# A change to a kernel

A Trainium2 kernel in Tile. Each change is traced through the code before it is run; then its result is given, and at the end why.

## The reference

~~~python
import numpy as np
import jax
import jax.numpy as jnp
def _softmax(x, axis=-1):
    return jax.nn.softmax(x, axis=axis)
def _gelu(x):
    return jax.nn.gelu(x, approximate=True)
def _silu(x):
    return jax.nn.silu(x)
def _sigmoid(x):
    return jax.nn.sigmoid(x)
def _layernorm(x, axis=-1, eps=1e-05):
    m = jnp.mean(x, axis=axis, keepdims=True)
    v = jnp.var(x, axis=axis, keepdims=True)
    return (x - m) / jnp.sqrt(v + eps)
def _scatter_add(tgt, idx, src, axis=0):
    return tgt.at[idx].add(src)
def _segment_sum(src, seg, n):
    return jax.ops.segment_sum(src, seg, n)
kernel_name = 'mk_gnn_preln_d1_gnn_r8_4bba0d'
def setup_inputs(seed: int=0):
    np.random.seed(seed)
    _w = jnp.asarray
    def _rec_inputs():
        import jax
        import jax.numpy as jnp
        _gk = jax.random.key(seed)
        x = -0.000202 + 1 * jax.random.normal(jax.random.fold_in(_gk, 1), (12500, 128), jnp.float32)
        src = jax.random.randint(jax.random.fold_in(_gk, 2), (400000,), 0, 12500, jnp.int32)
        dst = jnp.minimum((12500 * jax.random.uniform(jax.random.fold_in(_gk, 3), (400000,)) ** 2.0).astype(jnp.int32), 99999)
        _o = jnp.argsort(dst, stable=True)
        src = src[_o]
        dst = dst[_o]
        edge_attr_20 = jax.random.uniform(jax.random.fold_in(_gk, 12), (400000, 20), jnp.float32, 0.0, 1)
        edge_weight = jax.random.uniform(jax.random.fold_in(_gk, 13), (400000,), jnp.float32, 0.0, 0.999998)
        return (x, src, dst, edge_attr_20, edge_weight)
    x, src, dst, edge_attr_20, edge_weight = _rec_inputs()
    def _L0_gnn_setup():
        import jax, jax.numpy as jnp
        import numpy as np
        from jax.scipy.special import erf
        N_NODES = 6250
        N_EDGES = 100000
        N_BASIS = 128
        N_RBF = 20
        N_FILT = 128
        def smu(x, alpha=0.01, mu=2.5):
            return ((1 + alpha) * x + (1 - alpha) * x * erf(mu * (1 - alpha) * x)) / 2
        key = jax.random.key(seed)
        ks = jax.random.split(key, 16)
        x = jax.random.normal(ks[0], (N_NODES, N_BASIS), dtype=jnp.float32)
        f_ij = jax.random.uniform(ks[1], (N_EDGES, N_RBF), dtype=jnp.float32)
        rcut_ij = jax.random.uniform(ks[2], (N_EDGES,), dtype=jnp.float32)
        idx_i = jnp.sort(jax.random.randint(ks[3], (N_EDGES,), 0, N_NODES))
        idx_j = jax.random.randint(ks[4], (N_EDGES,), 0, N_NODES)
        s = lambda n: 1.0 / np.sqrt(n)
        W_in2f = jax.random.normal(ks[5], (N_FILT, N_BASIS), dtype=jnp.float32) * s(N_BASIS)
        W_f1 = jax.random.normal(ks[6], (N_FILT, N_RBF), dtype=jnp.float32) * s(N_RBF)
        b_f1 = jnp.zeros((N_FILT,), jnp.float32)
        W_f2 = jax.random.normal(ks[7], (N_FILT, N_FILT), dtype=jnp.float32) * s(N_FILT)
        b_f2 = jnp.zeros((N_FILT,), jnp.float32)
        W_o1 = jax.random.normal(ks[8], (N_BASIS, N_FILT), dtype=jnp.float32) * s(N_FILT)
        b_o1 = jnp.zeros((N_BASIS,), jnp.float32)
        W_o2 = jax.random.normal(ks[9], (N_BASIS, N_BASIS), dtype=jnp.float32) * s(N_BASIS)
        b_o2 = jnp.zeros((N_BASIS,), jnp.float32)
        return dict(x=x, f_ij=f_ij, rcut_ij=rcut_ij, idx_i=idx_i, idx_j=idx_j, W_in2f=W_in2f, W_f1=W_f1, b_f1=b_f1, W_f2=W_f2, b_f2=b_f2, W_o1=W_o1, b_o1=b_o1, W_o2=W_o2, b_o2=b_o2)
    _L0_gnn_all = _L0_gnn_setup()
    _L0_gnn_in = {k: v for k, v in _L0_gnn_all.items() if k in ('W_in2f', 'W_f1', 'b_f1', 'W_f2', 'b_f2', 'W_o1', 'b_o1', 'W_o2', 'b_o2')}
    del _L0_gnn_all
    return {'x': x, 'src': src, 'dst': dst, 'edge_attr_20': edge_attr_20, 'edge_weight': edge_weight, 'L0_gnn_W_in2f': _L0_gnn_in['W_in2f'], 'L0_gnn_W_f1': _L0_gnn_in['W_f1'], 'L0_gnn_b_f1': _L0_gnn_in['b_f1'], 'L0_gnn_W_f2': _L0_gnn_in['W_f2'], 'L0_gnn_b_f2': _L0_gnn_in['b_f2'], 'L0_gnn_W_o1': _L0_gnn_in['W_o1'], 'L0_gnn_b_o1': _L0_gnn_in['b_o1'], 'L0_gnn_W_o2': _L0_gnn_in['W_o2'], 'L0_gnn_b_o2': _L0_gnn_in['b_o2']}
def reference(x, src, dst, edge_attr_20, edge_weight, L0_gnn_W_in2f, L0_gnn_W_f1, L0_gnn_b_f1, L0_gnn_W_f2, L0_gnn_b_f2, L0_gnn_W_o1, L0_gnn_b_o1, L0_gnn_W_o2, L0_gnn_b_o2):
    import jax
    import jax.numpy as jnp
    def _L0_gnn_ref(x, f_ij, rcut_ij, idx_i, idx_j, W_in2f, W_f1, b_f1, W_f2, b_f2, W_o1, b_o1, W_o2, b_o2):
        import jax, jax.numpy as jnp
        import numpy as np
        from jax.scipy.special import erf
        N_NODES = 6250
        N_EDGES = 100000
        N_BASIS = 128
        N_RBF = 20
        N_FILT = 128
        def smu(x, alpha=0.01, mu=2.5):
            return ((1 + alpha) * x + (1 - alpha) * x * erf(mu * (1 - alpha) * x)) / 2
        h = x @ W_in2f.T
        Wij = smu(f_ij @ W_f1.T + b_f1) @ W_f2.T + b_f2
        Wij = Wij * rcut_ij[:, None]
        x_ij = h[idx_j] * Wij
        agg = jax.ops.segment_sum(x_ij, idx_i, num_segments=h.shape[0])
        out = smu(agg @ W_o1.T + b_o1) @ W_o2.T + b_o2
        return out
    h = jnp.maximum(_layernorm(x, axis=-1), 0.0)
    x = x + _L0_gnn_ref(h, edge_attr_20, edge_weight, src, dst, L0_gnn_W_in2f, L0_gnn_W_f1, L0_gnn_b_f1, L0_gnn_W_f2, L0_gnn_b_f2, L0_gnn_W_o1, L0_gnn_b_o1, L0_gnn_W_o2, L0_gnn_b_o2)
    return x
_drawn_inputs = setup_inputs
def setup_inputs(seed=0):
    import zlib
    import numpy as np
    out = dict(_drawn_inputs(seed))
    spreads = {'L0_gnn_b_f1': (0.0, 0.1),
     'L0_gnn_b_f2': (0.0, 0.1),
     'L0_gnn_b_o1': (0.0, 0.1),
     'L0_gnn_b_o2': (0.0, 0.1)}
    factors = {}
    for name, (base, spread) in spreads.items():
        noise = np.random.default_rng([zlib.crc32(name.encode()), seed]).standard_normal(out[name].shape)
        drawn = base * np.exp(spread * noise) if base else spread * noise
        out[name] = jnp.asarray(drawn.astype(out[name].dtype))
    for name, factor in factors.items():
        out[name] = (out[name] * factor).astype(out[name].dtype)
    return out
~~~

## The kernel

This version passes the check below. Parts that the changes do not touch are left out, as marked.

~~~python
import math
from contextlib import ExitStack
import concourse.bass as bass
import concourse.tile as tile
from concourse import mybir
from concourse._compat import with_exitstack
from concourse.masks import make_identity
F32 = mybir.dt.float32
BF = mybir.dt.bfloat16
I32 = mybir.dt.int32
F16 = mybir.dt.float16
U8 = mybir.dt.uint8
# ... lines 13 to 16 left out
PSUM = bass.MemoryType.PSUM
P = 128
EPS = 1e-5
ALPHA, MU = 0.01, 2.5
ZS = MU * (1.0 - ALPHA) * math.sqrt(2.0)
GC = (1.0 - ALPHA) / ZS
LIN = ALPHA / GC
SUP = 8
# ... lines 25 to 35 stand in the diff
SIGMA = 4.6
ROW = P + 1
BIG = 2047.0
ZP = 128
ROUND = 12582912.0
NOBIN_ROW = float(1 << 17)
# ... lines 42 to 61 left out
):
    nc = tc.nc
    N, D = x.shape
    R, E = f_t.shape
    NT = E // P
# ... lines 67 to 73 left out
    sups = chunks(NT, SUP)
    NS = len(sups)
    PER = SUP // GRP
    NG = (NT + GRP - 1) // GRP
# ... lines 78 to 85 left out
    EPOCHS = len(eps_of)
    CAP, ZMIN = [], []
    for a, n in eps_of:
        last_groups = UNPAIRED / (SUP // GRP)
        paired = n - last_groups if 0 < len(CAP) < len(eps_of) - 1 else 0
        if not CAP:
            paired = max(0, n - last_groups - FIRST_PAIRED / (SUP // GRP))
        late_one = len(CAP) >= len(eps_of) - SENT_LAST
        every = LATE_OF[1] / LATE_OF[0] if late_one else EVERY[len(CAP)]
        if late_one and paired:
            paired = n - LATE_FREE / (SUP // GRP)
        mean = (n + WIDER * paired / every) * SUP * P * P / N
        dev = SIGMA * math.sqrt((n + 2 * WIDER * paired / every) * SUP * P * P / N)
        CAP.append(math.ceil((mean + dev) / P) * P)
        ZMIN.append(max(0, math.floor((n * SUP * P * P / N - dev) / ZP) * ZP) if len(ZMIN) < BUFS else 0)
# ... lines 101 to 104 left out
    assert all(NB * c + P + max(CAP) + 2 * int(BIG) < NOBIN_ROW and c < BIG - 1 for c in CAP)
    const = ctx.enter_context(tc.tile_pool(name="const", bufs=1))
    dram = ctx.enter_context(tc.tile_pool(name="dram", bufs=1, space=bass.MemoryType.DRAM))
    HEAD = 4
    h_dram = dram.tile([N + P, 3 * D], BF, name="h_dram")
# ... lines 110 to 116 stand in the diff
    tab = dram.tile([N + P, D], F32, name="tab")
    NEWS = 20
    BATCH = 6
    STACK = 6 * R
    w_parts = dram.tile([2 * (STACK + 3), P], BF, name="w_parts")
    f_parts = dram.tile([STACK * (NS - NEWS), SUP * P], BF, name="f_parts")
# ... lines 123 to 132 left out
    def rows_in_thirds():
        nc.vector.tensor_scalar(prow, pcol, float(WIN), -float(WIN), op0=ALU.is_ge, op1=ALU.mult)
        nc.vector.tensor_add(prow, prow, pcol)
        nc.vector.tensor_scalar(late, pcol, float(2 * WIN), -float(WIN), op0=ALU.is_ge, op1=ALU.mult)
        nc.vector.tensor_add(prow, prow, late)
        nc.vector.tensor_scalar(nrow, prow, -1.0, None, op0=ALU.mult)
# ... lines 139 to 148 left out
    def early_constants():
# ... lines 150 to 152 left out
        nc.vector.tensor_scalar(lift, ident, BIG, None, op0=ALU.mult)
        nc.vector.scalar_tensor_tensor(tri, irow, pcol, lift, op0=ALU.is_gt, op1=ALU.add)
        nc.vector.tensor_scalar(pneg, pcol, -1.0, None, op0=ALU.mult)
        nc.vector.memset(bad, 0.0)
# ... lines 157 to 159 left out
    bad = const.tile([P, 5 + 2 * EPOCHS], F32, name="bad")
    lh = const.tile([P, 2, NC], F32, name="lh")
    EARLY = eps_of[-SENT_LAST][0]
    kept_tile = EARLY * SUP
    ix_kept = const.tile([P, NT - kept_tile], I32, name="ix_kept")
    kept_rows = dram.tile([P, NT - kept_tile, ROW], F32, name="kept_rows")
    assert NB <= 256
    hi_w, lo_w = [const.tile([P, -(-NT // 4) * 4], U8, name=name) for name in ("hi_b", "lo_b")]
    hi_b, lo_b = hi_w[:, 0:NT], lo_w[:, 0:NT]
# ... lines 169 to 177 left out
    mark = const.tile([P, GRP], F32, name="mark")
# ... lines 179 to 184 left out
    shift = const.tile([P, 1], F32, name="shift")
# ... lines 186 to 217 left out
    def rows_of_h(b, n, xn, xt, left, hs, psum):
# ... lines 219 to 222 left out
        def normed():
            for j in range(n):
                nc.scalar.activation(xn[:, j], x_sb[:, b + j, :], AF.Identity, scale=rstd[:, b + j:b + j + 1],
                                     bias=down[:, b + j:b + j + 1])
# ... lines 227 to 239 left out
        def first_copy():
            nc.scalar.activation(hs[:, :n, 0, :], kept[0][:, :n], AF.Copy)
        def first_rest():
            nc.vector.tensor_sub(left[:, :n], kept[0][:, :n], hs[:, :n, 0, :])
        def second_copy():
            nc.scalar.activation(hs[:, :n, 1, :], left[:, :n], AF.Copy)
# ... lines 246 to 251 left out
        def written():
            for to in (h_dram, h_head)[:1 + (b < HEAD)]:
                nc.sync.dma_start(to[b * P:(b + n) * P, :].rearrange("(b p) d -> p b d", p=P),
                                  hs[:, :n].rearrange("p n k d -> p n (k d)"))
        kept = [None]
# ... lines 257 to 274 left out
    def half(unit, po, ge):
        w = width(unit)
        nc.tensor.matmul(po[:, :w], w_o1, agg[:, unit[0] * P:unit[0] * P + w], start=True, stop=True)
        nc.scalar.activation(ge[:, :w], po[:, :w], AF.Gelu, scale=ZS / LIN, bias=bz)
    def bent(unit, po, ge, sm):
        w = width(unit)
        nc.vector.tensor_add(sm[:, :w], po[:, :w], ge[:, :w])
# ... lines 282 to 285 left out
    def stored(unit, py, xr, ys, queue):
        b, n, rows = unit
        nc.vector.tensor_add(ys[:rows, :n], py[:rows, :n], xr[:rows, :n, :])
        if rows == P:
            queue.dma_start(bin_rows(out, b, n), ys[:, :n])
        else:
            queue.dma_start(out[b * P:N, :], ys[:rows, 0])
# ... lines 293 to 299 stand in the diff
        marks = ps1.tile([P, GRP * P], F32, name="irow_ps")
        irow_ps = marks[:, 0:P]
        bins_ps = marks[:, (GRP - 1) * P:(GRP - 1) * P + NB // 2]
        mark_at = (0, P, 2 * P, P)
        NF = 3
        fbufs = [ld.tile([P, SUP * P], F32, name=f"f{i}", bufs=1) for i in range(NF)]
        def fill(i, engine):
            engine.memset(fbufs[i], 1.0)
        FEW = 10 * SUP
        def parts_tile():
            return edge.tile([P, GRP, 3, D], BF, name="hs")
# ... lines 311 to 313 left out
        def bank(name):
            banks.append(banks.pop(0))
            return ps1.tile([P, GRP, P], F32, name=banks[-1])
        def whole_bins(to, sf, si):
            nc.vector.tensor_copy(sf, si)
            rounded(to, sf, si.bitcast(F32))
        def rounded(to, sf, between):
            nc.vector.tensor_scalar(between, sf, 1.0 / P, -(P - 1) / (2.0 * P), op0=ALU.mult, op1=ALU.add)
            nc.vector.tensor_scalar(between, between, ROUND, None, op0=ALU.add)
            nc.vector.tensor_scalar(to, between, -ROUND, None, op0=ALU.add)
        def head_of(c, bank=bank):
            a, n = c * CH, min(CH, NT - c * CH)
            s0, m = a // GRP, (n + GRP - 1) // GRP
            rw = rowp.tile([P, ROWS, ROW], F32, name="rw").rearrange("p q r -> p (q r)")
# ... lines 328 to 332 left out
            kept = [None]
# ... lines 334 to 346 left out
            def spread():
                pb = kept[0] = bank("pb")
# ... lines 349 to 405 left out
        nc.scalar.activation(irow_ps, irow, AF.Copy)
# ... lines 407 to 409 left out
        nc.gpsimd.dma_start(h_dram[NB * P:N + P, :], zero[:N + P - NB * P, 0:3 * D // 2].bitcast(BF))
# ... lines 411 to 429 left out
        groups = [(t0 + a, g) for t0, nt in sups for a, g in chunks(nt, GRP)]
        flow, rest_of = [], list(range(EARLY, NS))
        start, gap = eps_of[1][0], (eps_of[5][0] - eps_of[1][0]) // (NS - EARLY)
        for s in range(EARLY):
            flow.append(s)
            if s >= start and (s - start) % gap == gap - 1 and rest_of:
                flow.append(rest_of.pop(0))
        flow += rest_of
        place_of = {s: i for i, s in enumerate(flow)}
        seq = [s * PER + i for s in flow for i in range(PER) if s * PER + i < NG]
        def at(p):
            return seq[p] if p < len(seq) else NG
# ... lines 442 to 446 left out
        paired, host, wanting, since_pair = {}, {}, [], 0
        ends_of = [(a + n) * PER - 1 for a, n in eps_of]
        for p, g in enumerate(seq):
            if g // PER >= EARLY:
                continue
# ... lines 452 to 458 stand in the diff
            elif wanting and p >= wanting[0][0] + 5:
                host[g] = wanting.pop(0)[1]
                assert k == epoch[host[g] // PER]
        assert not wanting
        LATE_END = eps_of[-1][0] * PER - 1
        late_pairs = [g for g in range(EARLY * PER + 2, LATE_END - 3) if (g - EARLY * PER) % LATE_OF[1] >= LATE_OF[1] - LATE_OF[0]]
        pair_no = {g: i for i, g in enumerate(list(paired) + late_pairs)}
# ... lines 466 to 471 left out
        assert len(late_pairs) * GRP <= NB
        late_keys = mv.rearrange("p b s -> p (b s)")[:, NB:NB + len(late_pairs) * GRP].rearrange("p (g j) -> p g j", j=GRP)
        so_end = const.tile([P, NB], F16, name="so_end")
        def load(s):
            if s >= NS:
                return
            t0, nt = sups[s]
            e0, n = t0 * P, nt * P
            if place_of[s] >= NEWS:
                i = place_of[s] - NEWS
                whole = fbufs[(NEWS + i // 2) % NF].bitcast(BF)
                if i % 2 == 0 and i < 2 * NF:
                    nc.vector.memset(whole[96:P, :], 1.0)
                fb = whole[:, i % 2 * SUP * P:(i % 2 + 1) * SUP * P]
# ... lines 486 to 496 left out
        def targets(s):
            t0, nt = sups[s]
            e0, n = t0 * P, nt * P
            rb = ld.tile([P, SUP * P], U8, name="rbc", bufs=3)
            nc.sync.dma_start(rb[:, :n], rel_dram[:, e0:e0 + n].to_broadcast([P, n]))
            loaded[s] += (rb,)
            if s < FEW // SUP:
# ... lines 504 to 506 left out
        def window(s):
            hw = ld.tile([P, PER, D], BF, name="hw")
# ... lines 509 to 515 left out
        def pick_part(g):
# ... lines 517 to 520 left out
                onehot[s] = edge.tile([P, SUP * P], BF, name="oh", bufs=3)
            o, n = i * GRP * P, groups[g][1] * P
            oh = onehot[s][:, o:o + n]
# ... lines 524 to 539 left out
        def double(s, engine):
# ... lines 541 to 543 left out
            to = doubled[s] = cnt.tile([P, SUP, 2], F16, name="ed")
# ... lines 545 to 562 left out
            return cnt.tile([P, GRP * P], F32, name="hic", bufs=2)
        def places_of_counts(g, n):
            kept = s_of(g) >= EARLY
# ... lines 566 to 617 left out
        def count(g):
# ... lines 619 to 641 left out
            if g + 1 == BY:
# ... lines 643 to 646 left out
                nc.vector.tensor_scalar(bad[:, 3:4], mm[:, 0:1], float(ZMIN[0]), None, op0=ALU.is_gt)
            if (g + 1 in first or g + 1 == NG) and g != LATE_END:
                limits_of(epoch[g // PER], after)
        def limits_of(k, after):
# ... lines 651 to 656 left out
                nc.vector.tensor_scalar(bad[:, i:i + 1], mm[:, 0:1], float(CAP[k]), None, op0=ALU.is_gt)
                nc.vector.tensor_scalar(bad[:, i + 1:i + 2], mm[:, 1:2], float(ZMIN[k]), None, op0=ALU.is_lt)
        def read(g):
            if g >= NG:
                return
            n = groups[g][1] + (g in host)
            pc, sl = counts.pop(g)
            nc.vector.tensor_reduce(sl[:, :n], pc[:, :n], op=ALU.max, axis=AX.X)
            slots[g] = sl
        def number(g):
# ... lines 667 to 669 left out
            t0, hic = begins[k]
            if s_of(g) < EARLY:
                ix = cnt.tile([P, GRP + 1], I32, name="ix", bufs=12)
            else:
                ix = ix_kept[:, t - kept_tile:t - kept_tile + n]
            sl = slots.pop(g)
            taken[g] = ix
            if g in pair_no:
                key = cnt.tile([P, GRP], F32, name="key") if g in paired else late_keys[:, late_pairs.index(g)]
                nc.vector.scalar_tensor_tensor(key, sl[:, :n], BIG + CAP[k] - 2, hic[:, t - t0:t - t0 + n],
                                               op0=ALU.min, op1=ALU.add)
                keys_of[g] = key
                if g not in paired:
                    nc.scalar.activation(ix[:, :2], key[:, :2], AF.Copy)
                return
            nc.vector.scalar_tensor_tensor(ix[:, :n], sl[:, :n], BIG + CAP[k] - 1, hic[:, t - t0:t - t0 + n],
                                           op0=ALU.min, op1=ALU.add)
# ... lines 687 to 693 stand in the diff
                nc.tensor.transpose(kt[:, j * P:(j + 1) * P], keys_of[g][:, j:j + 1].to_broadcast([P, P]), ident)
            matched[g] = kt
        def match(g):
            kt, key = matched[g], keys_of.pop(g)
            pp = edge.tile([P, 6 * P], F32, name="mt", bufs=2)
            for i in range(2):
                nc.vector.scalar_tensor_tensor(pp[:, i * 2 * P:(i + 1) * 2 * P].rearrange("p (j e) -> p j e", j=2),
                                               kt[:, :2 * P].rearrange("p (j e) -> p j e", j=2), key[:, 2 + i:3 + i],
                                               onesb.unsqueeze(1).to_broadcast([P, 2, P]),
                                               op0=ALU.is_equal, op1=ALU.mult, accum_out=met_of(g, i))
            matched[g] = (kt, pp)
        def rank_left(g):
            kt = matched[g][0]
# ... lines 707 to 709 left out
        def place_left(g):
            kt, pp = matched[g]
            at_ = cnt.tile([P, 2], F32, name="at")
            nc.vector.tensor_tensor(at_, spot, kt[:, 2 * P:2 * P + 2], op=ALU.subtract)
            nc.vector.tensor_tensor(pp[:, 4 * P:].rearrange("p (j e) -> p j e", j=2),
                                    irow_ps.unsqueeze(1).to_broadcast([P, 2, P]),
                                    at_.unsqueeze(2).to_broadcast([P, 2, P]), op=ALU.is_equal)
        left_at = {}
        def number_left(g):
# ... lines 719 to 731 stand in the diff
        def late_left(g):
            i = late_pairs.index(g) % LATE_LEFTS
            if len(late_lefts) <= i // 3:
                late_lefts.append(edge.tile([P, GRP * P], F32, name="ge"))
            o = i % 3 * (ROW + 1)
            return late_lefts[i // 3][:, o:o + ROW + 1]
        LATE_LEFTS = 6
        def take_pairs(g):
            po, ms, k = matched.pop(g), mixed[g], epoch[s_of(g)]
            lt = cnt.tile([P, ROW + 1], F32, name="lt", bufs=6) if g in paired else late_left(g)
# ... lines 742 to 748 stand in the diff
        def new(g):
            return place_of[s_of(g)] >= NEWS
        def by_edge(g):
            return new(g) and s_of(g) < EARLY
        def hide(g):
# ... lines 754 to 758 left out
            pu_names.append(pu_names.pop(0))
            nc.tensor.matmul(pu[:, :n], w1s if new(g) else w_f1, loaded[g // PER][0][:, o:o + n], start=True, stop=True)
            units_of[g] = pu
        def bend(g):
# ... lines 763 to 765 left out
            ge = edge.tile([P, GRP * P], F32, name="ge")
            nc.scalar.activation(ge[:, :n], units_of[g][:, :n], AF.Gelu, scale=ZS)
            hidden[g] = ge
        def smooth(g):
            if g >= NG:
                return
            if new(g):
                units_of.pop(g)
                return
            n = groups[g][1] * P
            sm = edge.tile([P, GRP * P], F32, name="sm", bufs=3)
            nc.vector.scalar_tensor_tensor(sm[:, :n], units_of.pop(g)[:, :n], LIN, hidden[g][:, :n],
                                           op0=ALU.mult, op1=ALU.add)
            hidden[g] = sm
        rows_of = {}
        def gather(g):
# ... lines 782 to 785 left out
            oh, hw = onehot[g // PER], loaded[g // PER][2]
            ph = ps1.tile([P, GRP * P], F32, name="ph")
            if by_edge(g):
                for j in range(groups[g][1]):
                    a = o + j * P
                    nc.tensor.matmul(ph[:, j * P:(j + 1) * P], oh[:3 * WIN, a:a + P], hw[:3 * WIN, g % PER, :],
# ... lines 792 to 794 left out
            if g // PER < FEW // SUP:
                for q in range(3):
                    nc.tensor.matmul(ph[:, :n], hw[:, q * D:(q + 1) * D], oh[:, o:o + n], start=(q == 0), stop=(q == 2))
            else:
                nc.tensor.matmul(ph[:, :n], hw[:3 * WIN, g % PER, :], oh[:3 * WIN, o:o + n], start=True, stop=True)
            rows_of[g] = ph
        def take(g):
# ... lines 802 to 804 left out
            hg = edge.tile([P, GRP * P], F32, name="hg")
            if by_edge(g):
                t = groups[g][0]
                for j in range(groups[g][1]):
                    nc.scalar.activation(hg[:, j * P:(j + 1) * P], rows_of[g][:, j * P:(j + 1) * P], AF.Copy,
                                         scale=w_sb[:, t + j:t + j + 1])
                rows_of[g] = hg
                return
            nc.scalar.activation(hg[:, :n], rows_of[g][:, :n], AF.Copy)
            rows_of[g] = hg
        pws = {}
        def weigh(g):
# ... lines 817 to 819 left out
            pw = ps1.tile([P, GRP * P], F32, name="pw")
            pws[g] = pw
            if not new(g):
                nc.tensor.matmul(pw[:, :n], w_f2, hidden.pop(g)[:, :n], start=True, stop=True)
                return
            ge, fb, o = hidden.pop(g), loaded[g // PER][0], g % PER * GRP * P
            if not by_edge(g):
                nc.tensor.matmul(pw[:, :n], w_f2, ge[:, :n], start=True, stop=False)
                nc.tensor.matmul(pw[:, :n], wls, fb[:, o:o + n], start=False, stop=True)
                return
            for a in range(0, n, P):
                nc.tensor.matmul(pw[:, a:a + P], ge[:, a:a + P], w_f2, start=(a == 0), stop=False, skip_group_check=True)
            for a in range(0, n, P):
# ... lines 833 to 863 stand in the diff
                mixed[g] = ms
                return
            mt = edge.tile([P, 6 * P], F32, name="mt", bufs=2)[:, :GRP * P]
            if new(g):
                nc.vector.tensor_tensor(mt[:, :n], pws.pop(g)[:, :n], rows_of.pop(g)[:, :n], op=ALU.mult)
                mixed[g] = mt
                return
            nc.vector.scalar_tensor_tensor(mt[:, :n], pws.pop(g)[:, :n], b2, rows_of.pop(g)[:, :n],
                                           op0=ALU.add, op1=ALU.mult)
            mixed[g] = mt
        def turn(g):
# ... lines 875 to 878 left out
            mt = mixed.pop(g)
            for j in range(n):
                if s_of(g) < EARLY:
                    nc.tensor.transpose(pt[:, j, :], mt[:, j * P:(j + 1) * P], ident)
                else:
                    nc.tensor.matmul(pt[:, j, :], mt[:, j * P:(j + 1) * P], w_o1, start=True, stop=True)
            mixed[g] = pt
        def send(g):
            if by_edge(g):
# ... lines 888 to 894 stand in the diff
                nc.scalar.activation(ms[:, j, 0:P], pt[:, j], AF.Copy, scale=w_sb[:, t + j:t + j + 1])
            if s_of(g) >= EARLY:
                nc.scalar.dma_start(kept_rows[:, t - kept_tile:t - kept_tile + n, :], ms[:, :n, :])
                return
            scatter(g, ms)
        def places_in(g, ms):
            t, n = groups[g]
            m = epoch[s_of(g)] // BUFS
            if m:
                nc.scalar.activation(ms[:, :n, P], lo_b[:, t:t + n], AF.Identity, bias=mark[:, m:m + 1])
            else:
                nc.scalar.activation(ms[:, :n, P], lo_b[:, t:t + n], AF.Copy)
        def scatter(g, ms):
# ... lines 908 to 919 stand in the diff
                k = epoch[g // PER]
                i = nc.gpsimd.indirect_dma_start(
                    out=(wide if g in host or g in pair_no else bufs)[k][:, :],
                    out_offset=bass.IndirectOffsetOnAxis(ap=ix, axis=0), in_=rows, in_offset=None)
                apart(i, f"slots{k}", f"slots{k}")
                if g < BY:
                    apart(i, "cleared", "filled")
# ... lines 927 to 934 left out
        def behind(k, c, n):
            i = order_of[k].index(c) + n
            return order_of[k][i] if i < len(order_of[k]) else None
        def fetch(k, c):
# ... lines 939 to 942 left out
            rw = rowp.tile([P, ROWS, ROW], F32, name="rw")
# ... lines 944 to 986 left out
        def fold():
            dst = plain.pop(0)
            w = dst.shape[1]
            po = ps1.tile([P, GRP * P], F32, name=("pu", "ph")[len(folded) % 2])
# ... lines 991 to 1022 left out
        LEFT = 24
        def few_places():
            nc.vector.scalar_tensor_tensor(lo_b[:, 0:FEW], hi_b[:, 0:FEW], -float(P), ssf, op0=ALU.mult, op1=ALU.add)
        def other_starts():
            m = tiles_of(0)
            nc.vector.tensor_scalar(begins[0][1][:, FEW:m], hi_b[:, FEW:m], float(CAP[0]), -BIG, op0=ALU.mult, op1=ALU.add)
# ... lines 1029 to 1038 left out
        def single_bank(name):
            return ps1.tile([P, GRP, P], F32, name=name)
        onehot[0] = edge.tile([P, SUP * P], BF, name="oh", bufs=3)
        loaded[0] = (fbufs[0], None, h_first.rearrange("p b k d -> p (b k d)"))
        pu, pw, ph, pt = [ps1.tile([P, GRP * P], F32, name=name) for name in ("pu", "pw", "ph", "pt")]
# ... lines 1044 to 1050 stand in the diff
            0, 1, *[rw[:, j * GRP:(j + 1) * GRP, 0:P] for j in range(3)], h_first,
            lambda name: {"pt": pt, "ph": ph}[name].rearrange("p (j e) -> p j e", j=GRP))
        spin = bank("pb")
        def idle(n):
            for _ in range(n):
# ... lines 1056 to 1060 left out
        def smooth_cut(o, w):
            nc.vector.scalar_tensor_tensor(sm[:, o:o + w], pu[:, o:o + w], LIN, ge[:, o:o + w], op0=ALU.mult, op1=ALU.add)
# ... lines 1063 to 1065 left out
        def take_cut(o, w):
            nc.scalar.activation(hg[:, o:o + w], ph[:, o:o + w], AF.Copy)
        def weigh_cut(o, w):
            nc.tensor.matmul(pw[:, o:o + w], w_f2, sm[:, o:o + w], start=True, stop=True)
        def mix_cut(o, w):
            nc.vector.scalar_tensor_tensor(mt[:, o:o + w], pw[:, o:o + w], b2, hg[:, o:o + w], op0=ALU.add, op1=ALU.mult)
        def turn_tile(j):
            nc.tensor.transpose(pt[:, j * P:(j + 1) * P], mt[:, j * P:(j + 1) * P], ident)
        def send_tile(j, ix):
            nc.scalar.activation(ms[:, j, 0:P], pt[:, j * P:(j + 1) * P], AF.Copy, scale=w_sb[:, j:j + 1])
            scatter_tile(0, ms, ix, j)
# ... lines 1077 to 1079 left out
        stats(edge, 0)
        nc.scalar.activation(rstd[:, 0:1], mv[:, 0:1, 1], AF.Sqrt, bias=eps)
# ... lines 1082 to 1085 left out
        for b in range(1, HEAD):
            stats(edge, b)
        nc.tensor.transpose(pw[:FEW, 0:P], dsf, ident)
        spread_tiles(0, pb0, 0, 1)
        turned()
        nc.scalar.activation(few, pw[:FEW, 0:P], AF.Copy)
# ... lines 1092 to 1096 left out
        nc.scalar.activation(rstd[:, 1:HEAD], mv[:, 1:HEAD, 1], AF.Sqrt, bias=eps)
# ... lines 1098 to 1109 left out
        nc.scalar.activation(w_f2, w_f2, AF.Copy, scale=GC)
# ... lines 1111 to 1345 left out
        HALF = SUP * P // 2
        def splitting(s0, c, h, early_one):
# ... lines 1348 to 1372 left out
            def kept_away():
                to = f_parts[(s0 - NEWS) * STACK:(s0 - NEWS + c) * STACK, h * HALF:(h + 1) * HALF]
                to = to.rearrange("(r x) e -> r x e", x=6)
# ... lines 1376 to 1482 left out
        assert not todo and by_edge(seq[-1])
        pu_names[:] = ["pu"]
        wanted = units
        def homes():
# ... lines 1487 to 1497 left out
            for name in ("hg", "sm", "hg", "sm", "sm"):
                yield edge.tile([P, GRP * P], F32, name=name, bufs=3 if name == "sm" else 2)
            yield zero[:, 0:GRP * P]
            yield edge.tile([P, 6 * P], F32, name="mt", bufs=2)[:, :GRP * P]
# ... lines 1502 to 1508 left out
        def biased(n):
            if 0 <= n < len(wanted):
                with_bias(*rows_got[n], nc.vector)
        back = {}
# ... lines 1513 to 1532 stand in the diff
            for a, b, at_ in ((0, n, met), (n, len(pair_no), more_met)):
                by_pair = at_[:, :2 * (b - a)].rearrange("p (g i) -> p g i", i=2)
                for i in range(2):
                    nc.tensor.matmul(few_met[:, a:b], ones_h, by_pair[:, :, i], start=(i == 0), stop=(i == 1))
# ... lines 1537 to 1543 stand in the diff
            nc.vector.tensor_scalar(bad[:, 0:1], ends[:, 0:1], 0.0, None, op0=ALU.is_lt)
            nc.vector.tensor_scalar(bad[:, 1:2], ends[:, 1:2], float(WIN - 1), None, op0=ALU.is_gt)
            bs = const.tile([P, 1], F32, name="bs")
            nc.vector.tensor_reduce(bs, bad, op=ALU.add, axis=AX.X)
            pn = ps1.tile([P, GRP * P], F32, name="pc")[:, 0:1]
# ... lines 1549 to 1552 left out
        since, of_left, ranks = [so_end], {}, {}
        def count_left(g):
            i = late_pairs.index(g)
            so = rings[1][:, i % 8]
            rows_of_bins(epoch[s_of(g)])
            nc.vector.scalar_tensor_tensor(so, bin_row, left_of[g][1], since[0], op0=ALU.is_equal, op1=ALU.add)
# ... lines 1559 to 1563 left out
        def place_of_left(g):
            k = epoch[s_of(g)]
            pc, sl = of_left.pop(g)
            nc.vector.tensor_reduce(sl[:, 0:1], pc[:, 0], op=ALU.max, axis=AX.X)
            ix = ranks[g] = cnt.tile([P, GRP + 1], I32, name="ix", bufs=12)
            nc.vector.scalar_tensor_tensor(ix[:, 0:1], sl[:, 0:1], BIG + CAP[k] - 1, left_of[g][1],
                                           op0=ALU.min, op1=ALU.add)
        g1 = EARLY * PER
# ... lines 1572 to 1576 left out
        for g in range(g1, NG):
            k = chores(g)
            refill(g + AHEAD_OF)
            if g + 2 in late_pairs:
                spread_keys(g + 2)
                match(g + 2)
            if g + 1 in late_pairs:
                permute(g + 1)
# ... lines 1585 to 1591 stand in the diff
                place_left(g + 2)
            if g - 1 in late_pairs:
                place_of_left(g - 1)
            if g in late_pairs:
                number_left(g)
# ... lines 1597 to 1613 left out
                latest[name] = rowp.tile(shape, F32, name=name, **({"bufs": 2} if name == "se" else {}))
            return latest[name][:, i % 3 * GRP:i % 3 * GRP + units[i][1]]
        def fetch_unit(i):
            if i < len(units):
                b, n, _ = units[i]
                rw = thirds["rw"][i] = third("rw", i, [P, ROWS, ROW])
# ... lines 1620 to 1628 left out
        def summed_up(i):
            n, rw, se = units[i][1], thirds["rw"].pop(i), thirds["se"].pop(i)
# ... lines 1631 to 1635 left out
        def bend_unit(i):
            w = width(units[i])
            ge = edge.tile([P, GRP * P], F32, name="ge")
            nc.scalar.activation(ge[:, :w], part_of(units[i]), AF.Gelu, scale=ZS / LIN, bias=bz)
            sm = bent_of[i] = edge.tile([P, SUP * P], BF, name="oh", bufs=3).bitcast(F32)
            engine = nc.gpsimd if units[i][1] == GRP else nc.vector
            engine.tensor_add(sm[:, :w], part_of(units[i]), ge[:, :w])
        def rest_unit(i):
            if 0 <= i < len(units):
                out_of[i] = ps1.tile([P, GRP, P], F32, name=("pu", "ph", "pw", "pt")[i % 4])
                rest(units[i], bent_of.pop(i), out_of[i])
        def store_unit(i):
            if not 0 <= i < len(units):
# ... lines 1649 to 1655 stand in the diff
                nc.gpsimd.tensor_add(ys, ys, xr)
                nc.sync.dma_start(bin_rows(out, b, n), ys)
            else:
                stored(unit, py, xr, ys, nc.sync)
        for i in range(4 * 3):
# ... lines 1661 to 1679 left out
    with tc.If(flag > 0):
        with tc.tile_pool(name="gl", bufs=1) as gl, tc.tile_pool(name="gps", bufs=1, space=PSUM) as gps:
# ... lines 1682 to 1688 left out
            nc.vector.tensor_scalar(drop, pcol, float(N), None, op0=ALU.add)
            before = gl.tile([P, P], F32, name="before")
            nc.vector.tensor_scalar(before, irow, pcol, None, op0=ALU.is_lt)
            fb = gl.tile([R + 1, P], F32, name="gfb")
            nc.vector.memset(fb, 1.0)
            with tc.For_i(0, NT, 1) as t:
# ... lines 1695 to 1701 left out
                h3 = gl.tile([P, 3 * D], BF, name="gh3")
# ... lines 1703 to 1705 left out
                hg = gl.tile([P, D], F32, name="ghg")
# ... lines 1707 to 1726 left out
                pw = gps.tile([P, P], F32, name="gpw")
                nc.tensor.matmul(pw, onesb[0:1], b2row, start=True, stop=False)
                nc.tensor.matmul(pw, sm, w_f2, start=False, stop=True)
                ms = gl.tile([P, P], F32, name="gms")
# ... lines 1731 to 1738 left out
                ix = gl.tile([P, 1], I32, name="gix")
# ... lines 1740 to 1752 left out
        with tc.tile_pool(name="gfin", bufs=1) as fin, tc.tile_pool(name="gfps", bufs=1, space=PSUM) as fps:
            for unit in units:
                xr, ys = fin.tile([P, GRP, P], F32, name="xr"), fin.tile([P, GRP, P], F32, name="ys")
                ge, sm = fin.tile([P, GRP * P], F32, name="fge"), fin.tile([P, GRP * P], F32, name="fsm")
                po, py = fps.tile([P, GRP * P], F32, name="gpo"), fps.tile([P, GRP, P], F32, name="gpy")
# ... lines 1758 to 1800 left out
~~~

## The check

Each version is built for the chip and then run in the instruction-level simulator with its race detector on. The run must end, and the outputs must be finite and agree with the reference within bounds. A version can fail by a data race, a semaphore race, a deadlock, NaN or inf, wrong values, a read of memory that it has not written, or a refusal by the build. The simulator fills memory that was never written with NaN and refuses most reads of bytes that still belong to an earlier tile. Tile gives a tile its slot at its first write; tiles of one tag take their slots in the order in which the code first writes them, while other ready work may be reordered; a deadlock over slots is found when the kernel is built.

## Change 1, to the kernel above

~~~diff
--- before.py
+++ after.py
@@ -25,11 +25,12 @@
 GRP = 4
 WIN = 42
 PARTS = (59, 58, 58, 58, 47, 37, 27, 24, 16, 7)
-EVERY = (3,) + (2.5,) * 7
+EVERY = (3,) * 5 + (2.5,) * 3
 UNPAIRED = 10
 FIRST_PAIRED = 50
-LATE_OF = 2, 3
+LATE_OF = 1, 3
 LATE_FREE = 6
+LEFT_ROWS = 112
 WIDER = 0.17
 SENT_LAST = 2
 BUFS = 3
@@ -110,7 +111,7 @@
     h_head = dram.tile([HEAD * P, 3 * D], BF, name="h_head")
     rel_dram = dram.tile([1, E], U8, name="rel_dram")
     SPILL = P + int(BIG) + max(CAP)
-    SPILLS = 4
+    SPILLS = 3
     stores = [dram.tile([NB * CAP[k] + SPILLS * SPILL, ROW], F32, name=f"buf{k}") for k in range(min(BUFS, EPOCHS))]
     bufs = [stores[k % BUFS][0:NB * CAP[k], :] for k in range(EPOCHS)]
     wide = [stores[k % BUFS][0:NB * CAP[k] + SPILLS * SPILL, :] for k in range(EPOCHS)]
@@ -293,7 +294,7 @@
     with tc.tile_pool(name="ld", bufs=4) as ld, \
             tc.tile_pool(name="edge", bufs=2) as edge, \
             tc.tile_pool(name="cnt", bufs=3) as cnt, \
-            tc.tile_pool(name="msg", bufs=8) as msg, \
+            tc.tile_pool(name="msg", bufs=9) as msg, \
             tc.tile_pool(name="row", bufs=4) as rowp, \
             tc.tile_pool(name="ps1", bufs=1, space=PSUM) as ps1, \
             tc.manual_schedule(engines={ET.PE, ET.DVE, ET.Activation, ET.SP}):
@@ -452,7 +453,7 @@
             since_pair += 1
             k = epoch[g // PER]
             if (since_pair >= (math.floor, math.ceil)[len(paired) % 2](EVERY[k]) and (k or p >= FIRST_PAIRED)
-                    and seq[p - 1] // PER < EARLY and g + UNPAIRED < ends_of[k]):
+                    and max(seq[p - 2:p]) // PER < EARLY and g + UNPAIRED < ends_of[k]):
                 paired[g] = len(paired)
                 wanting.append((p, g))
                 since_pair = 0
@@ -687,7 +688,7 @@
             if g in host:
                 nc.vector.scalar_tensor_tensor(ix[:, GRP:], sl[:, GRP:], BIG + CAP[k] - 1, left_of[host[g]][1],
                                                op0=ALU.min, op1=ALU.add)
-        keys_of, left_of, matched, apart_of = {}, {}, {}, {}
+        keys_of, left_of, matched = {}, {}, {}
         def spread_keys(g):
             kt = ps1.tile([P, GRP * P], F32, name="pt" if g in paired else "pw")
             for j in range(2):
@@ -719,13 +720,13 @@
             (po, at_), i = left_at.pop(g), SPILLS * epoch[s_of(g)] + pair_no[g] % SPILLS
             nc.vector.tensor_scalar(at_, po, NOBIN_ROW, drow[:, i:i + 1], op0=ALU.add, op1=ALU.min)
         def permute(g):
-            pp, cd = matched.pop(g)[1], apart_of.pop(g)
+            pp, ms = matched.pop(g)[1], mixed[g]
             po = ps1.tile([P, GRP * P], F32, name="pt")
             for j in range(3):
                 w = ROW + 1 if j == 2 else ROW
                 for i in range(2):
                     o = (4 + i if j == 2 else 2 * i + j) * P
-                    nc.tensor.matmul(po[:, j * (ROW + 1):j * (ROW + 1) + w], pp[:, o:o + P], cd[:, i, :w],
+                    nc.tensor.matmul(po[:, j * (ROW + 1):j * (ROW + 1) + w], pp[:, o:o + P], ms[:, i, ROW:ROW + w],
                                      start=(i == 0), stop=(i == 1))
             matched[g] = po
         late_lefts = []
@@ -742,7 +743,7 @@
             at_ = cnt.tile([P, 1], F32, name="lat")
             o = 2 * (ROW + 1)
             left_at[g] = (lt[:, ROW:], at_)
-            nc.scalar.activation(ms[:, 1::2, :], po[:, :o].rearrange("p (j r) -> p j r", j=2)[:, :, 0:ROW], AF.Copy)
+            nc.scalar.activation(ms[:, :, ROW:2 * ROW], po[:, :o].rearrange("p (j r) -> p j r", j=2)[:, :, 0:ROW], AF.Copy)
             nc.scalar.activation(lt, po[:, o:o + ROW + 1], AF.Copy)
             left_of[g] = (lt[:, :ROW], at_)
         units_of = {}
@@ -833,31 +834,37 @@
                 nc.tensor.matmul(pw[:, a:a + P], fb[:, o + a:o + a + P], wls, start=False, stop=(a + P == n),
                                  skip_group_check=True)
         mixed = {}
+        def message_tile():
+            return msg.tile([P, 2 * (2 * ROW + 1)], F32, name="ms")
+        def as_rows(ms):
+            return ms[:, :GRP * ROW].rearrange("p (j r) -> p j r", r=ROW)
+        def as_pairs(ms):
+            return ms.rearrange("p (u r) -> p u r", u=2)
+        def by_tile(pairs):
+            return pairs[:, :, 0:2 * ROW].rearrange("p u (a r) -> p a u r", a=2)
         def mix(g):
             if g >= NG:
                 return
             n = groups[g][1] * P
             if by_edge(g):
                 t, n = groups[g]
-                ms = msg.tile([P, GRP, ROW], F32, name="ms")
+                ms = message_tile()
                 pw, hg = pws.pop(g), rows_of.pop(g)
                 if g in paired:
                     k = epoch[s_of(g)]
                     m, t0, hic = k // BUFS, *begins[k]
-                    cd = msg.tile([P, 2, ROW + 1], F32, name="cd", bufs=2)
-                    pw, hg = [v.rearrange("p (j f) -> p j f", f=P) for v in (pw, hg)]
+                    ms = mixed[g] = as_pairs(ms)
+                    pw, hg = [v.rearrange("p (a u f) -> p a u f", a=2, f=P) for v in (pw, hg)]
                     nc.scalar.activation(taken[g][:, :2], keys_of[g][:, :2], AF.Copy)
-                    nc.vector.tensor_tensor(cd[:, :, 0:P], pw[:, 2:], hg[:, 2:], op=ALU.mult)
-                    nc.vector.tensor_tensor(ms[:, 0::2, 0:P], pw[:, :2], hg[:, :2], op=ALU.mult)
-                    for to, a in ((cd, t + 2), (ms[:, 0::2], t)):
-                        if m:
-                            nc.scalar.activation(to[:, :, P], lo_b[:, a:a + 2], AF.Identity, bias=mark[:, m:m + 1])
-                        else:
-                            nc.scalar.activation(to[:, :, P], lo_b[:, a:a + 2], AF.Copy)
-                    nc.scalar.activation(cd[:, :, P + 1], hic[:, t + 2 - t0:t + 4 - t0], AF.Identity, bias=shift)
-                    apart_of[g] = cd
-                    mixed[g] = ms
+                    nc.vector.tensor_tensor(by_tile(ms)[:, :, :, 0:P], pw, hg, op=ALU.mult)
+                    place = lo_b[:, t:t + GRP].rearrange("p (a u) -> p a u", a=2)
+                    if m:
+                        nc.scalar.activation(by_tile(ms)[:, :, :, P], place, AF.Identity, bias=mark[:, m:m + 1])
+                    else:
+                        nc.scalar.activation(by_tile(ms)[:, :, :, P], place, AF.Copy)
+                    nc.scalar.activation(ms[:, :, 2 * ROW], hic[:, t + 2 - t0:t + 4 - t0], AF.Identity, bias=shift)
                     return
+                ms = as_rows(ms)
                 nc.vector.tensor_tensor(ms[:, :n, 0:P], pw.rearrange("p (j f) -> p j f", f=P)[:, :n],
                                         hg.rearrange("p (j f) -> p j f", f=P)[:, :n], op=ALU.mult)
                 places_in(g, ms)
@@ -888,7 +895,7 @@
                 scatter(g, mixed.pop(g))
                 return
             t, n = groups[g]
-            ms = msg.tile([P, GRP, ROW], F32, name="ms")
+            ms = as_rows(message_tile())
             places_in(g, ms)
             pt = mixed.pop(g)
             for j in range(n):
@@ -908,12 +915,12 @@
             ix = taken.pop(g)
             if g in pair_no:
                 for j in range(2):
-                    scatter_rows(g, ms[:, 2 * j:2 * j + 2].rearrange("p j r -> p (j r)"), ix[:, j:j + 1])
+                    scatter_rows(g, ms[:, j, 0:2 * ROW], ix[:, j:j + 1])
                 return
             for j in range(groups[g][1]):
                 scatter_tile(g, ms, ix, j)
             if g in host:
-                scatter_rows(g, left_of.pop(host[g])[0], ix[:, GRP:])
+                scatter_rows(g, left_of.pop(host[g])[0][:LEFT_ROWS], ix[:LEFT_ROWS, GRP:])
         def scatter_tile(g, ms, ix, j):
                 scatter_rows(g, ms[:, j, :], ix[:, j:j + 1])
         def scatter_rows(g, rows, ix):
@@ -1044,7 +1051,7 @@
         ge, hg = [edge.tile([P, GRP * P], F32, name=name) for name in ("ge", "hg")]
         sm = edge.tile([P, GRP * P], F32, name="sm", bufs=3)
         mt = edge.tile([P, 6 * P], F32, name="mt", bufs=2)[:, :GRP * P]
-        ms = msg.tile([P, GRP, ROW], F32, name="ms")
+        ms = as_rows(message_tile())
         few = edge.tile([FEW, P], U8, name="few", bufs=1)
         rw = rowp.tile([P, ROWS, ROW], F32, name="rw")
         normed, turned, shorn, product, first_part, other_parts, first_copy, first_rest, *_ = rows_of_h(
@@ -1513,20 +1520,16 @@
         def refill(g):
             if g < NG:
                 t, n = groups[g]
-                back[g] = msg.tile([P, GRP, ROW], F32, name="ms")
+                ms, kept = message_tile(), kept_rows[:, t - kept_tile:t - kept_tile + n, :]
                 if g in pair_no:
                     t0, hic = begins[epoch[s_of(g)]]
-                    if late_pairs.index(g) % 5 < 3:
-                        cd = edge.tile([P, SUP * P], BF, name="oh", bufs=3).bitcast(F32)[:, :2 * (ROW + 1)]
-                        cd = apart_of[g] = cd.rearrange("p (j r) -> p j r", j=2)
-                    else:
-                        cd = apart_of[g] = msg.tile([P, 2, ROW + 1], F32, name="cd", bufs=2)
-                    nc.sync.dma_start(back[g][:, 0::2, :], kept_rows[:, t - kept_tile:t - kept_tile + 2, :])
-                    nc.sync.dma_start(cd[:, :, 0:ROW], kept_rows[:, t - kept_tile + 2:t - kept_tile + 4, :])
-                    nc.scalar.activation(cd[:, :, P + 1], hic[:, t + 2 - t0:t + 4 - t0], AF.Identity, bias=shift)
-                    mixed[g] = back[g]
+                    ms = back[g] = mixed[g] = as_pairs(ms)
+                    for a in range(2):
+                        nc.sync.dma_start(ms[:, :, a * ROW:(a + 1) * ROW], kept[:, 2 * a:2 * a + 2, :])
+                    nc.scalar.activation(ms[:, :, 2 * ROW], hic[:, t + 2 - t0:t + 4 - t0], AF.Identity, bias=shift)
                     return
-                nc.sync.dma_start(back[g][:, :n, :], kept_rows[:, t - kept_tile:t - kept_tile + n, :])
+                back[g] = as_rows(ms)
+                nc.sync.dma_start(back[g][:, :n, :], kept)
         def flag_formed():
             few_met = ps1.tile([P, GRP * P], F32, name="pc")[:, :len(pair_no)]
             n = min(len(pair_no), 3 * D // 2)
@@ -1537,7 +1540,7 @@
             least_met = const.tile([P, 1], F32, name="least_met")
             nc.vector.tensor_reduce(least_met, few_met, op=ALU.min, axis=AX.X)
             i = 4 + 2 * EPOCHS
-            nc.vector.tensor_scalar(bad[:, i:i + 1], least_met, float(P), None, op0=ALU.is_lt)
+            nc.vector.tensor_scalar(bad[:, i:i + 1], least_met, float(2 * P - LEFT_ROWS), None, op0=ALU.is_lt)
             ends = const.tile([P, 2], F32, name="ends")
             nc.vector.tensor_reduce(ends[:, 0:1], lh[:, 0], op=ALU.min, axis=AX.X)
             nc.vector.tensor_reduce(ends[:, 1:2], lh[:, 1], op=ALU.max, axis=AX.X)
@@ -1585,7 +1588,7 @@
                 take_pairs(g + 1)
             scatter(g, back.pop(g))
             if g - 3 in late_pairs:
-                scatter_rows(g - 3, left_of.pop(g - 3)[0], ranks.pop(g - 3)[:, 0:1])
+                scatter_rows(g - 3, left_of.pop(g - 3)[0][:LEFT_ROWS], ranks.pop(g - 3)[:LEFT_ROWS, 0:1])
             parts(lo + (hi - lo) // 2)
             if g + 2 in late_pairs:
                 rank_left(g + 2)
@@ -1649,7 +1652,7 @@
                 return
             py, (was, xr), unit = out_of.pop(i), rows_got.pop(0), units[i]
             assert was == unit
-            ys = msg.tile([P, GRP, ROW], F32, name="ms")[:, :, 0:P]
+            ys = as_rows(message_tile())[:, :, 0:P]
             if i % 3 == 1 and i < len(units) - 8:
                 b, n, rows = unit
                 nc.scalar.activation(ys, py, AF.Copy)
~~~

### Trace

1. The hunks in order.
 - `EVERY`, `LATE_OF` (now 1 of 3) and the new `LEFT_ROWS = 112`: pair spacing and the number of leftover rows scattered.
 - `SPILLS` 4 to 3: size of `stores`, and the index into `drow`.
 - `msg` bufs 8 to 9. Tag `cd` goes, and so does its use of `oh` slots in `refill`.
 - Pair choice looks at two previous places in `seq`.
 - `apart_of` goes. `permute` reads `ms[:, i, ROW:ROW + w]`, and `take_pairs` writes `ms[:, :, ROW:2 * ROW]`.
 - Helpers `message_tile`, `as_rows`, `as_pairs` and `by_tile`. `mix`, `send`, the head and `store_unit` use them.
 - `scatter` sends `ms[:, j, 0:2 * ROW]`. Leftover scatters use 112 partitions.
 - `refill` loads pairs into one tile. The flag threshold becomes `2 * P - LEFT_ROWS`.

2. Shapes. ROW = 129, so `message_tile` has 2 * 259 = 518 columns. `as_rows` takes 516 = 4 * 129. `as_pairs` gives u = 2, r = 259. `by_tile` takes 258 of each and splits it into a = 2, r = 129, giving [P, 2, 2, 129] with steps 129, 259, 1. In `mix`, `pw` and `hg` become "p (a u f)", so tile j = 2a + u. Tile 0 goes to column 0, tile 1 to 259, tile 2 to 129 and tile 3 to 388. Places come from `lo_b[:, t:t + GRP]` split the same way, so columns 128, 257, 387 and 516 are filled. The key offset goes to column 258 of each u, from `hic` of tiles 2 and 3. The sum of writes is 4 * 128 + 4 + 2 = 518, so every column has a writer.

3. Are the operands legal? The product has three free dimensions in the output (a, u, 128). The Trainium skill, in its page on DVE scalar operands, names the layout as three 3-D patterns, and its SBUF page puts partitions apart from the step/count pairs. Three free dimensions therefore fit. `pw` is the only PSUM tensor input; `hg` was copied to SBUF in `take`. The place copies have two free dimensions. This holds.

4. `permute` by hand. For j = 0, 1, w = 129 and the moving operand is `ms[:, i, 129:258]`, tile 2 + i. For j = 2, w = 130 and it is 129:259, which ends in the key column. The old `cd[:, i, :w]` held the same: tile 2 + i, its place, its offset. Output columns are 0:129, 130:259 and 260:390, all inside one 512-column bank. The weights `pp` at 0, 128 (i = 0) and 256, 384 (i = 1), plus 512 and 640, match what `match` and `place_left` fill.

5. Can `take_pairs` overwrite tiles 2 and 3 while the j = 2 matmuls still read them? The first ACT copy writes `ms[:, :, 129:258]` and reads `po[:, :260]` only, so its data read alone does not cover j = 2. The six matmuls stand earlier in program order, and the tile access history records the write after read on `ms` itself. The writer therefore waits for the last reader. `po` is also one bank, tracked by bank. The suspicion closes on both. The key column 258 is not overwritten.

6. The scatter. Before, the row pair was `ms[:, 2j:2j + 2]`: tile j, then the permuted rows j. Now `ms[:, j, 0:258]` is tile j at 0:129 and permuted rows j at 129:258, still one contiguous run. `scatter(g, mixed.pop(g))` receives the view set by `mixed[g] = as_pairs(ms)`. In the late loop `back[g]` is the same view.

7. `refill` of a late pair. For a = 0 tiles 0 and 1 go to columns 0:129 of each u; for a = 1 tiles 2 and 3 go to 129:258. `kept` has n = 4, since late pairs end before `LATE_END - 3`. `kept_rows` carries the place column, because `send` writes `ms[:, :n, :]` after `places_in`. The ACT write fills column 258. `mixed[g]` is set before `permute(g)`, which comes later in the loop. `kept` is local and clashes with nothing there.

8. Are leftovers lost by using 112 rows? Two tiles give 256 edges; matched ones travel in wide rows and the rest are ranked into `lt`. The flag was met < 128, that is more than 128 left. It is now met < 256 - 112 = 144, that is more than 112 left. Ranks 0 to 111 suffice whenever the flag is clear, and otherwise the path under `tc.If(flag > 0)` recomputes. The compression in `rank_left` is left out, but `place_left` compares the rank with `irow_ps`, as before. Rows and indices are cut alike, at partition 0. A rough mean from `WIDER`: 0.17 * 1024 / 2 is about 87 left, below 112.

9. Spill reuse. `i = SPILLS * epoch + pair_no % SPILLS`. Pairs three apart now share a region. Early spacing is 3, or 2.5 from epoch 5, so reuse comes after about 9 or 7.5 groups; it was about 10. Late spacing was 1.5 with four regions, so 6 groups; it is now 3 with three, so 9. The shortest distance grows from 6 to about 7.5. The body of `drow` and of `apart` is left out, so exact ordering of those DRAM writes stays partly open.

10. Pair lists. Late offsets from `EARLY * PER` are 2, 5, 8 and onward, one third of groups. `late_left` still takes i % 6 over two `ge` tiles, and three pieces of 130 fit 512. `late_keys` needs fewer columns. Only `k` up to 7 indexes `EVERY`, which has 8 entries. The two-place slice starts at p at least 50 for epoch 0, and larger later, so it is never empty. A host needs p + 5, while pairing stops 10 groups before an epoch end, so `assert not wanting` is reachable cleanly. CAP follows the lower pair rate: for late epochs `every` is 3.

11. Space and slots. Before, 8 * 2064 + 2 * 1040 = 18592 bytes raw; after, 9 * 2072 = 18648. With 32-byte padding it is 8 * 2080 + 2 * 1056 = 18752 against 9 * 2080 = 18720, so the pool does not grow. A paired `ms` lives from `mix` to its scatter, as before, and there is one more slot. `refill` frees the `oh` tag of a user. No new slot cycle appears; `AHEAD_OF` is left out.

12. Other users. The head's `as_rows(message_tile())` comes after the helpers' definitions. `store_unit` takes `[:, :, 0:P]`, shape [P, 4, 128], as before.

13. Weighing. The riskiest new access is the ACT write over tiles 2 and 3 in `take_pairs`, closed by the tracked reads of `permute`. Next is the spill sharing, whose shortest distance is no smaller than before. The threshold 144 agrees with 112 rows. The forecast is that the version passes, with the unseen spill ordering as the main doubt.

Verdict before the run: it passes the check (chance of passing: 77 in 100).

### Result

The version passed the check. It also gave the right result on a Trainium2 chip.

## Why change 1 passed

A near version produced NaN or inf:

~~~text
NonfiniteError: buf0_63 has 1161 nan elements, 0.5859375%
~~~

From that version to this one:

~~~diff
--- before.py
+++ after.py
@@ -31,5 +31,5 @@
 LATE_OF = 1, 3
 LATE_FREE = 6
-LEFT = 112
+LEFT_ROWS = 112
 WIDER = 0.17
 SENT_LAST = 2
@@ -921,5 +921,5 @@
                 scatter_tile(g, ms, ix, j)
             if g in host:
-                scatter_rows(g, left_of.pop(host[g])[0][:LEFT], ix[:LEFT, GRP:])
+                scatter_rows(g, left_of.pop(host[g])[0][:LEFT_ROWS], ix[:LEFT_ROWS, GRP:])
         def scatter_tile(g, ms, ix, j):
                 scatter_rows(g, ms[:, j, :], ix[:, j:j + 1])
@@ -1541,5 +1541,5 @@
             nc.vector.tensor_reduce(least_met, few_met, op=ALU.min, axis=AX.X)
             i = 4 + 2 * EPOCHS
-            nc.vector.tensor_scalar(bad[:, i:i + 1], least_met, float(2 * P - LEFT), None, op0=ALU.is_lt)
+            nc.vector.tensor_scalar(bad[:, i:i + 1], least_met, float(2 * P - LEFT_ROWS), None, op0=ALU.is_lt)
             ends = const.tile([P, 2], F32, name="ends")
             nc.vector.tensor_reduce(ends[:, 0:1], lh[:, 0], op=ALU.min, axis=AX.X)
@@ -1589,5 +1589,5 @@
             scatter(g, back.pop(g))
             if g - 3 in late_pairs:
-                scatter_rows(g - 3, left_of.pop(g - 3)[0][:LEFT], ranks.pop(g - 3)[:LEFT, 0:1])
+                scatter_rows(g - 3, left_of.pop(g - 3)[0][:LEFT_ROWS], ranks.pop(g - 3)[:LEFT_ROWS, 0:1])
             parts(lo + (hi - lo) // 2)
             if g + 2 in late_pairs:
~~~

The easiest break is the cut of the leftover rows to 112. The kernel function also contains the printed line `LEFT = 24`. A Python name assigned in a function is local throughout it, and its nested functions read that local. `LEFT_ROWS = 112` at module level has no such rival, so `left_of.pop(host[g])[0][:LEFT_ROWS]` and `ix[:LEFT_ROWS, GRP:]` send 112 rows. The threshold `float(2 * P - LEFT_ROWS)` is 144, which flags any pair with more than 112 left.

The near version named the constant `LEFT`. Its scatters then took 24 rows and its threshold was 232. For pairs with more than 24 left, the ranked rows past the first 24 never reached their slots. The message fits: 1161 NaN elements are 9 * 129, nine whole unwritten rows of `ROW` elements in `buf0_63`. That those nine are dropped leftovers is likely; the message names no instruction. The flag should choose the recomputation, but the simulator reports the NaN in the buffer first.

The deciding rule is Python scoping, read from the code; the message supports it. The repacking is sound separately: six matmuls in `permute` read tiles 2 and 3 before `take_pairs` overwrites them, and Tile tracks that order.

The trace in hindsight. The forecast was right. Step 8 came nearest: 256 - 112 = 144 matches the two cuts. It took `LEFT_ROWS` as 112 without checking the name against the printed `LEFT = 24`, which is the near version's fault.

Step 9 is false: "The shortest distance grows from 6 to about 7.5". With `(math.floor, math.ceil)` on 2.5 the gaps run 2, 3, 2, so three pairs span 7 groups at least.

The layout counts of steps 2, 4 and 6 and the byte sums of step 11 recount correctly. The estimate of 87 left in step 8 is a guess from `WIDER`. Step 9 rested on the left-out `drow` and `apart` lines, and step 11 on the unseen `AHEAD_OF`. The pass settles slot cycles for this version, and spill ordering only for the rows that this run scattered.

To carry over. When a change adds a module-level constant read inside a large kernel function and its nested functions, search that function for an assignment to the same name. Then check that every cut and its guard threshold use the intended value.
